# A change to a kernel

A Trainium2 kernel in raw Bass. Each change is traced through the code before it is run; then its result is given, and at the end why.

## The inputs

The reference program's inputs, by name, type and shape:

~~~text
x: float32 [32, 256, 256]
condB_t: float32 [32]
itok_B_34_63: int32 [32]
fside_Bx16xSxS_0: float32 [32, 16, 256, 256]
condB_dt: float32 [32]
condB_gatescore: float32 [32]
mask_Bx1xSxS_bk0: bool [32, 1, 256, 256]
L0_cond_W1: float32 [128, 512]
L0_cond_b1: float32 [512]
L0_cond_W2: float32 [512, 512]
L0_cond_b2: float32 [512]
L0_cond_Wsc: float32 [512, 256]
L0_cond_bsc: float32 [256]
L0_cond_Wsh: float32 [512, 256]
L0_cond_bsh: float32 [256]
L0_cond_gamma: float32 [256, 256]
L0_cond_beta: float32 [256, 256]
L0_cond_W_in: float32 [256, 256]
L0_cond_b_in: float32 [256]
L0_cond_W_out: float32 [256, 256]
L0_cond_b_out: float32 [256]
L1_cond_W_ada: float32 [256, 512]
L1_cond_b_ada: float32 [512]
L1_cond_Wq: float32 [256, 256]
L1_cond_bq: float32 [256]
L1_cond_Wk: float32 [256, 256]
L1_cond_bk: float32 [256]
L1_cond_Wv: float32 [256, 256]
L1_cond_bv: float32 [256]
L1_cond_Wo: float32 [256, 256]
L1_cond_bo: float32 [256]
L1_cond_W1: float32 [256, 1024]
L1_cond_b1: float32 [1024]
L1_cond_W2: float32 [1024, 256]
L1_cond_b2: float32 [256]
L1_cond_g2: float32 [256]
L1_cond_beta2: float32 [256]
L2_cond_A_grid: float32 [2, 256, 256]
L2_cond_B_grid: float32 [3, 256, 256]
L3_cond_Wq: float32 [256, 256]
L3_cond_bq: float32 [256]
L3_cond_Wk: float32 [256, 256]
L3_cond_bk: float32 [256]
L3_cond_Wv: float32 [256, 256]
L3_cond_bv: float32 [256]
L3_cond_Wo: float32 [256, 256]
L3_cond_bo: float32 [256]
L3_cond_W1: float32 [256, 1024]
L3_cond_b1: float32 [1024]
L3_cond_W2: float32 [1024, 256]
L3_cond_b2: float32 [256]
L3_cond_gamma1: float32 [256]
L3_cond_beta1: float32 [256]
L3_cond_gamma2: float32 [256]
L3_cond_beta2: float32 [256]
~~~

## The kernel

This version passes the check below. Parts that the changes do not touch are left out, as marked.

~~~python
import math
from collections import namedtuple
from contextlib import ExitStack
import numpy as np
import concourse.bass as bass
from concourse import mybir
F32 = mybir.dt.float32
F32R = mybir.dt.float32r
BF16 = mybir.dt.bfloat16
FP16 = mybir.dt.float16
U8 = mybir.dt.uint8
I32 = mybir.dt.int32
ALU = mybir.AluOpType
ACT = mybir.ActivationFunctionType
AX = mybir.AxisListType
# ... lines 16 to 26 left out
ROWS = {n: i for i, n in enumerate(("b_out", "bv1", "bo1", "b21", "bv3", "bo3", "b23"))}
SQUARE = {n: 8192 + 512 * i for i, n in enumerate(("W_in", "W_out", "o1", "o3", "q1", "k1", "v1", "q3", "k3", "v3"))}
PERIOD = 64
S3 = 160
def begin(layer, b):
# ... lines 32 to 38 stand in the diff
    "n1_tanh": -58, "n1_gate": -56, "win": -49, "win_out": -45,
# ... lines 40 to 121 stand in the diff
class Lane:
    def __init__(self, engine):
        self.op, self.passed = engine, {}
    def wait_ge(self, sem, value):
        if value > self.passed.get(sem.name, 0):
            self.passed[sem.name] = value
            self.op.wait_ge(sem, value)
def build(nc, A, OUT, scr, NB=32):
    starts = sorted((begin(layer, b) + 4 * n, layer, b, n) for b in range(NB) for layer in (1, 3) for n in range(8))
    units = [Unit(D, layer, b, n) for D, (_, layer, b, n) in enumerate(starts)]
    number = {(u.layer, u.b, u.n): u.D for u in units}
    due = {piece: {} for piece in P}
    for piece in P:
# ... lines 135 to 139 left out
    def at(t, piece):
        return due[piece].get(t, [])
    def unit_at(t, piece):
        return due[piece].get(t, [])
    def steps(t, piece, n, apart):
        return [(b, i) for i in range(n) for b in at(t - apart * i, piece)]
    with ExitStack() as ctx:
        def sb(name, shape, dt=F32):
            return ctx.enter_context(nc.sbuf_tensor(name, shape, dt))
        def sems(names):
            return [ctx.enter_context(nc.semaphore(n)) for n in names.split()]
        def units_of(name, n):
            return [sb(f"{name}{i}", [128, 512]) for i in range(n)]
        Wf = sb("Wf", [128, 4 * 2048 + len(SQUARE) * 512])
        ident = sb("ident", [128, 128])
# ... lines 155 to 161 left out
        caus = sb("caus", [128, 256])
        mh = sb("mh", [128, 2])
        hs, hb = sb("hs", [128, 2, 32]), sb("hb", [128, 2, 32])
        dtb, gtb = sb("dtb", [128, 32]), sb("gtb", [128, 32])
        MU = [sb(f"MU{i}", [128, 512], U8) for i in range(2)]
        MN = sb("MN", [128, 512], BF16)
        BT = [sb(f"BT{i}", [128, 1024]) for i in range(4)]
# ... lines 169 to 182 stand in the diff
        bF, bM, bT_ = bank[0:3]
        bS, bP, bV = bank[3:5], bank[5:7], bank[7]
        d_cols, d_t, d_it, d_wc0, d_wc1, d_wc2, d_wc3, d_bada, d_gb, d_win, d_wout, d_sq, d_rows, d_sc, d_scr = sems(
            "d_cols d_t d_it d_wc0 d_wc1 d_wc2 d_wc3 d_bada d_gb d_win d_wout d_sq d_rows d_sc d_scr")
        d_w1, d_w3, d_G, d_sten = sems("d_w1 d_w3 d_G d_sten")
        d_x, d_xn, d_ab = sems("d_x d_xn d_ab")
        d_m, d_bt, d_st, d_out = sems("d_m0 d_m1"), sems("d_bt0 d_bt1 d_bt2 d_bt3"), sems("d_st0 d_st1"), sems("d_out0 d_out1")
        g_const, g_zero, v_set, a_set, p_set, v_cf, v_mv = sems("g_const g_zero v_set a_set p_set v_cf v_mv")
        v_n1, p_n1, g_n1, a_n1, p_win, a_win = sems("v_n1 p_n1 g_n1 a_n1 p_win a_win")
        v_n2, p_n2, g_n2, a_n2, p_wout, g_xb = sems("v_n2 p_n2 g_n2 a_n2 p_wout g_xb")
# ... lines 193 to 201 stand in the diff
        p_c3, a_c3, p_o3, v_t, g_t, p_t4, a_t4, p_w3, a_w3, a_ge, p_w4, v_o = sems(
            "p_c3 a_c3 p_o3 v_t g_t p_t4 a_t4 p_w3 a_w3 a_ge p_w4 v_o")
# ... lines 204 to 206 left out
        def row2(name):
            a = ROWS[name] * 256
            return rows[:, a:a + 256].unsqueeze(1).broadcast_to([128, 2, 256])
        def v2(t):
            return t[:, :].rearrange("p (a n) -> p a n", a=2)
# ... lines 212 to 217 left out
        def half(t, i):
            return t[:, i * 256:i * 256 + 256]
# ... lines 220 to 225 left out
        CW = [*AA, *BB, QU[3], QH[3], KU[3]]
# ... lines 227 to 233 left out
        eh = z1[:, 320:384]
        adar, adab = z2[0:32, :], z3[0:32, :]
# ... lines 236 to 242 stand in the diff
        def width(layer, q):
            return 128 if layer == 3 and q == 0 else 256
        def front_bank(layer, b):
# ... lines 246 to 251 stand in the diff
            return bM if layer == 1 else bT_
        def stack_done(D):
            return 144 * (D // 4 + 1)
        def score_of(D, q):
            return 2 * D + q + 1
        def bias_of(D, q, h):
# ... lines 258 to 263 stand in the diff
            S.op.dma_start(cols[:, :], A["cols"]).then_inc(d_cols, 16)
            def conditioning(sem, a, z):
                for i in range(a, z):
                    S.op.dma_start(CW[i][:, :], A["wc"][:, i * 512:i * 512 + 512]).then_inc(sem, 16)
            def square(sem, first, last):
                a, z = SQUARE[first], SQUARE[last] + 512
                S.op.dma_start(Wf[:, a:z], A["wf"][:, a:z]).then_inc(sem, 16)
            conditioning(d_wc0, 0, 1)
            S.op.dma_start(ti, A["itok"].unsqueeze(0).broadcast_to([128, 32])).then_inc(d_it, 16)
            conditioning(d_wc1, 1, 5)
            S.op.dma_start(XT[:, :], A["xT"][0]).then_inc(d_x, 16)
# ... lines 275 to 281 left out
            S.op.dma_start(rows[:, :], A["rows"].unsqueeze(0).broadcast_to([128, len(ROWS) * 256])).then_inc(d_rows, 16)
            S.op.dma_start(X[0][:, :], A["x"][0]).then_inc(d_xn, 16)
            square(d_sq, "o1", "v3")
            S.op.dma_start(dtb[:, :], A["dt"].unsqueeze(0).broadcast_to([128, 32])).then_inc(d_sc, 16)
            S.op.dma_start(gtb[:, :], A["gate"].unsqueeze(0).broadcast_to([128, 32])).then_inc(d_sc, 16)
            q3 = lambda t: t.rearrange("p (a n) -> p a n", a=2)
            for t in ticks:
                for b in at(t, "scr"):
                    if b == 0:
                        S.wait_ge(v_set, 48)
                        S.op.dma_start(scr[:, :], adar).then_inc(d_scr, 16)
# ... lines 293 to 298 stand in the diff
                        S.wait_ge(v_o, 2 * (b - 5) + 2)
                        S.op.dma_start(X[b % 5][:, :], A["x"][b]).then_inc(d_xn, 16)
                for b in at(t, "ld_ab"):
                    S.wait_ge(d_scr, 16)
                    S.wait_ge(g_x1, 7 * (b - 1) + 6)
                    S.op.dma_start(AB[:, :], scr[b, :].unsqueeze(0).broadcast_to([128, 512])).then_inc(d_ab, 16)
                for b in at(t, "ld_mask"):
                    S.wait_ge(g_mn, b - 1)
# ... lines 307 to 313 left out
                for u in unit_at(t, "stack"):
                    if u.n % 2 == 0:
                        J, j, x = u.D // 2, u.n // 2, u.layer
# ... lines 317 to 351 left out
        def gpsimd():
            G = Lane(nc.gpsimd)
            G.op.memset(ident[:, :], 0.0).then_inc(g_const, 1)
            G.op.memset(caus[:, :], 0.0).then_inc(g_const, 1)
            G.wait_ge(g_const, 1)
            G.op.affine_select(out=ident[:, :], in_=ident[:, :], compare_op=ALU.not_equal, fill=1.0, base=0,
                               pattern=[[-1, 128]], channel_multiplier=1).then_inc(g_const, 1)
            G.wait_ge(g_const, 2)
            G.op.affine_select(out=caus[:, 128:256], in_=caus[:, 128:256], compare_op=ALU.is_ge, fill=NEG, base=0,
                               pattern=[[-1, 128]], channel_multiplier=1).then_inc(g_const, 1)
# ... lines 362 to 368 stand in the diff
                G.wait_ge(sem, n + 1)
# ... lines 370 to 377 left out
            def split_lo(t, x):
                for b in at(t, f"q{x}_lo"):
                    G.wait_ge(a_q[x], 3 * b + 3)
                    G.op.tensor_tensor(f32r(QU[x]), QU[x][:, :], QH[x][:, :], ALU.subtract).then_inc(g_q[x], 1)
# ... lines 382 to 400 stand in the diff
                    G.wait_ge(g_bt, 8 * b)
                    G.op.tensor_scalar(MN[:, :], MU[b % 2][:, :], NEG, None, ALU.mult).then_inc(g_mn, 1)
                for u in unit_at(t, "mask_add"):
                    if u.layer == 1:
                        k = 8 * u.b + u.n
                        G.wait_ge(d_bt[k % 4], 16 * (k // 4 + 1))
                        G.wait_ge(g_mn, u.b + 1)
                        G.op.tensor_tensor(v2(BT[k % 4]), v2(BT[k % 4]), MN[:, :].unsqueeze(1).broadcast_to([128, 2, 512]),
                                           ALU.add).then_inc(g_bt, 1)
# ... lines 410 to 472 left out
        def vector():
# ... lines 474 to 479 left out
            def wrap(e0, k, y, n):
                c1, c2 = 6.28125, 0.00193500518798828125
# ... lines 482 to 647 left out
            def attention(t):
                for q in range(2):
                    for u in unit_at(t, f"bias{q}"):
                        D, x, w = u.D, u.layer, width(u.layer, q)
                        V.wait_ge(p_score, score_of(D, q))
                        V.wait_ge(p_flip, head_of(D - 3, 1))
                        if x == 1:
                            k = 8 * u.b + u.n
                            V.wait_ge(g_bt, k + 1)
                        else:
                            V.wait_ge(g_const, 4)
                        for h in range(2):
# ... lines 660 to 663 left out
                                plus = caus[:, 128:256] if q == 0 else caus[:, :]
# ... lines 665 to 694 stand in the diff
                    all_stats(XT, sm1, v_n1, 10 * b)
# ... lines 696 to 698 left out
                for b in at(t, "n1_center"):
                    V.wait_ge(p_wout, b)
                    all_center(XT, sm1, v_n1)
# ... lines 702 to 739 left out
                    token_stats(x, smx, v_x1, 5 * b + 1)
# ... lines 741 to 748 stand in the diff
                    V.wait_ge(p_o1, b + 1)
# ... lines 750 to 767 left out
            def stencil(t):
                p, m, w1, low, r = *AA[0:4], bM
# ... lines 770 to 840 left out
        def scalar():
# ... lines 842 to 850 left out
            def attention(t):
                for q in range(2):
                    for u in unit_at(t, f"exp{q}"):
                        w = width(u.layer, q)
                        for h in range(2):
# ... lines 856 to 867 stand in the diff
            def token_norm(x, out, s, sem):
                for i in range(2):
                    S.op.activation(half(out, i), half(x, i), ACT.Identity, scale=s[:, i:i + 1],
                                    bias=s[:, 2 + i:3 + i]).then_inc(sem, 1)
            def to_cols(out, ps, sem, scale, bias):
# ... lines 873 to 879 stand in the diff
                        if b > 0:
                            for j in (4, 6):
                                D = number[x, b - 1, j]
                                S.wait_ge(d_st[D // 2 % 2], stack_done(D))
# ... lines 884 to 902 stand in the diff
                    S.wait_ge(v_n1, 10 * b + 9)
                    S.op.activation(bF[:, :], FU[:, :], ACT.Tanh).then_inc(a_n1, 1)
                for b in at(t, "win_out"):
                    S.wait_ge(v_set, 21)
                    S.wait_ge(p_win, b + 1)
                    to_cols(FY, bF, a_win, lambda m: 1.0, lambda m: col("b_in", m))
                for b in at(t, "n2_tanh"):
                    S.wait_ge(v_n2, 10 * b + 9)
                    S.op.activation(bF[:, :], FU[:, :], ACT.Tanh).then_inc(a_n2, 1)
                for b in at(t, "x1_norm"):
                    S.wait_ge(g_x1, 7 * b + 4)
# ... lines 914 to 920 stand in the diff
                    S.wait_ge(p_c1, b + 1)
                    S.op.activation(MC[:, :], bM[:, :], ACT.Copy).then_inc(a_c1, 1)
                for b in at(t, "m1_norm"):
                    S.wait_ge(g_m1, 5 * b + 4)
                    S.wait_ge(p_o1, b + 1)
# ... lines 926 to 931 stand in the diff
                    S.wait_ge(v_s, 17 * b)
                    to_cols(AA[g], wide_bank(1, b, g), a_w1, lambda m: 1.0, lambda m: col("bf1", 2 * g + m))
                for b in at(t, "w1_gelu"):
                    for g in range(4):
                        S.wait_ge(a_w1, 8 * b + 2 * g + 2)
                        S.op.activation(AA[g][:, :], AA[g][:, :], ACT.Gelu_apprx_sigmoid).then_inc(a_h1, 1)
                for b in at(t, "m3_norm"):
                    S.wait_ge(g_m3, 5 * b + 4)
                    S.wait_ge(d_out[b % 2], 16 * (b // 2))
# ... lines 941 to 957 stand in the diff
                    to_cols(BB[g], wide_bank(3, b, g), a_w3, lambda m: 1.0, lambda m: col("bf3", 2 * g + m))
                    if b == NB - 1:
                        gelu(b, g)
                for b in at(t, "w3_gelu"):
                    if b < NB - 1:
                        for g in range(4):
                            gelu(b, g)
        def tensor():
            T = Lane(nc.tensor)
            def small(ps, n_out, n_k, weight, rhs):
                for m in range(n_out):
                    for k in range(n_k):
                        last = T.op.matmul(ps[:, m * 32:m * 32 + 32], weight(k, m), rhs(k), start=(k == 0), stop=(k == n_k - 1))
# ... lines 971 to 990 left out
            def ada_rows():
                T.wait_ge(d_wc3, 32)
                T.wait_ge(v_set, 42)
                for k in range(2):
                    last = T.op.matmul(bP[0][0:32, :], hc[:, 8 + k, :], CW[9 + k][:, :], start=(k == 0), stop=(k == 1))
                last.then_inc(p_set, 1)
            def lin_T(ps, name, x):
                a = SQUARE[name]
                for m in range(2):
                    for k in range(2):
                        last = T.op.matmul(half(ps, m), Wf[:, a + k * 256 + m * 128:a + k * 256 + m * 128 + 128], half(x, k),
                                           start=(k == 0), stop=(k == 1))
                return last
            def lin_N(ps, name, x):
                a = SQUARE[name]
                for m in range(2):
                    for k in range(2):
                        last = T.op.matmul(half(ps, m), x[:, k * 256 + m * 128:k * 256 + m * 128 + 128],
                                           Wf[:, a + k * 256:a + k * 256 + 256], start=(k == 0), stop=(k == 1))
                return last
            def turn(ps, x):
                for d in range(2):
                    for s in range(2):
                        last = T.op.transpose(ps[:, d * 256 + s * 128:d * 256 + s * 128 + 128],
                                              x[:, s * 256 + d * 128:s * 256 + d * 128 + 128], ident[:, :])
                return last
            def widen(ps, x, w, g):
                for f in range(2):
                    for d in range(2):
                        c = w * 2048 + d * 1024 + (2 * g + f) * 128
                        last = T.op.matmul(half(ps, f), Wf[:, c:c + 128], half(x, d), start=(d == 0), stop=(d == 1))
                return last
            def narrow(ps, x, w, g):
                for f in range(2):
                    for q in range(2):
                        c = w * 2048 + (2 * g + f) * 256
                        last = T.op.matmul(half(ps, q), x[:, f * 256 + q * 128:f * 256 + q * 128 + 128], Wf[:, c:c + 256],
# ... lines 1028 to 1030 left out
            def attention(t):
                for q in range(2):
                    for u in unit_at(t, f"score{q}"):
                        D, et, w = u.D, u.n % 2, width(u.layer, q)
                        i = D // 2 % 2
                        k2 = Ks[i][0:96, et * 512:et * 512 + 512].rearrange("p (h k) -> p h k", h=2)
                        T.wait_ge(d_st[i], stack_done(D))
                        T.wait_ge(v_bias, bias_of(D - 1, q, 1))
                        T.op.matmul(bS[q][:, 0:2 * w].rearrange("p (h k) -> p h k", h=2),
                                    Qs[i][0:96, et * 256 + q * 128:et * 256 + q * 128 + 128], k2[:, :, 0:w],
                                    start=True, stop=True).then_inc(p_score, 1)
# ... lines 1042 to 1071 stand in the diff
                    T.wait_ge(d_sq, 16)
                    if x == 1:
# ... lines 1074 to 1076 left out
                    lin_T(front_bank(x, b), f"q{x}", H).then_inc(p_q[x], 1)
                for b in at(t, f"k{x}"):
                    T.wait_ge(a_q[x], 3 * b + 2)
                    lin_T(front_bank(x, b), f"k{x}", H).then_inc(p_k[x], 1)
# ... lines 1081 to 1087 left out
            for t in ticks:
# ... lines 1089 to 1111 left out
                for b in at(t, "wout"):
                    T.wait_ge(v_n2, 10 * b + 10)
                    T.wait_ge(d_wout, 16)
                    lin_N(bF, "W_out", FU).then_inc(p_wout, 1)
                    if b == 0:
                        warm(WARM["wout"])
                for b in at(t, "t1"):
                    T.wait_ge(g_x1, 7 * b + 6)
# ... lines 1120 to 1126 stand in the diff
                for b in at(t, "o1"):
                    T.wait_ge(a_c1, b + 1)
                    lin_N(bM, "o1", MC).then_inc(p_o1, 1)
                for b in at(t, "t2"):
                    T.wait_ge(a_m1, 2 * b + 2)
                    turn(bM, MC).then_inc(p_t2, 1)
# ... lines 1133 to 1145 left out
                for b in at(t, "s_mm"):
# ... lines 1147 to 1149 left out
                    for q, up, low in ((0, 1, 0), (1, 2, 3)):
                        for n, (k, w) in enumerate(((up, AA[1]), (low, AA[3]))):
                            last = T.op.matmul(half(bM, q), Gm[:, 128 * k:128 * k + 128], half(w, q), start=False,
                                               stop=(n == 1), skip_group_check=True)
                    last.then_inc(p_s, 1)
                for b in at(t, "t3"):
                    T.wait_ge(a_m3, 2 * b + 2)
                    T.wait_ge(v_o, 2 * (b - 2) + 2)
                    if b == NB - 1:
                        T.wait_ge(v_v[1], NB)
# ... lines 1160 to 1166 stand in the diff
                        T.wait_ge(v_v[3], NB - 1)
                        T.wait_ge(v_o, 2 * b)
                    else:
                        T.wait_ge(v_s, 17 * NB)
# ... lines 1171 to 1183 stand in the diff
                    if b < NB - 1:
                        T.wait_ge(a_w3, 8 * b + 2 * g)
                    else:
                        T.wait_ge(v_v[3], NB)
                        if g > 1:
                            T.wait_ge(a_w3, 8 * b + 2 * g - 2)
                    widen(wide_bank(3, b, g), TN, 2, g).then_inc(p_w3, 1)
# ... lines 1191 to 1223 left out
    G = np.zeros((256, 256), f)
# ... lines 1225 to 1257 left out
        "G": np.concatenate([_tiles(np.ascontiguousarray(G.T)), _tiles(np.ascontiguousarray(G2.T))], axis=1),
# ... lines 1259 to 1274 left out
~~~

## The check

Each version is built for the chip and then run in the instruction-level simulator with its race detector on. The run must end, and the outputs must be finite and agree with the reference within bounds. A version can fail by a data race, a semaphore race, a deadlock, NaN or inf, wrong values, a read of memory that it has not written, or a refusal by the build. The simulator fills memory that was never written with NaN and refuses most reads of bytes that still belong to an earlier tile.

## Change 1, to the kernel above

~~~diff
--- before.py
+++ after.py
@@ -32,7 +32,7 @@
     return PERIOD * b + (S3 if layer == 3 else 0)
 P = {
     "score0": -2, "score1": 0, "bias0": 1, "bias1": 3, "exp0": 3, "exp1": 6, "flip0": 7, "flip1": 7,
-    "high0": 8, "high1": 8, "low0": 10, "low1": 10, "pv0": 12, "pv1": 12, "pvn": 15,
+    "ev0": 8, "ev1": 10, "pv": 13, "cx": 14, "ct": 16, "pvn": 17,
     "ld_bt": -14, "mask_add": -9, "stack": -10,
     "ld_x": -103, "ld_xn": -34, "ld_ab": -34, "ld_mask": -109, "mask": -25,
     "n1_stats": -81, "n1_ones": -68, "n1_sum": -66, "n1_center": -65, "n1_rstd": -66, "n1_scale": -60,
@@ -40,82 +40,80 @@
     "n2_stats": -39, "n2_ones": -39, "n2_sum": -38, "n2_center": -36, "n2_rstd": -36, "n2_scale": -34,
     "n2_tanh": -31, "n2_gate": -31, "xb": -33, "wout": -30, "x1": -28, "x1_rstd": -25, "x1_norm": -25,
     "ada": -23, "t1": -21, "t1_out": -20, "x1_bo": -3, "q1": -19, "q1_out": -17, "q1_lo": -13,
-    "k1": -17, "k1_out": -13, "k1_lo": -10, "v1": -13, "v1_out": -9, "v1_hi": -5, "v1_sub": 7, "v1_mid": 8,
-    "v1_lo": 10,
-    "c1": 44, "c1_out": 45, "o1": 45, "m1": 47, "m1_rstd": 47, "m1_norm": 53, "m1_b": 71, "t2": 54, "t2_out": 54,
+    "k1": -17, "k1_out": -13, "k1_lo": -10, "v1": -13, "v1_out": -9,
+    "c1": 46, "c1_out": 46, "o1": 47, "m1": 49, "m1_rstd": 49, "m1_norm": 53, "m1_b": 71, "t2": 54, "t2_out": 54,
     "w1": 57, "w1_out": 58, "w1_gelu": 66, "w2": 68, "f1": 74,
     "s_pm": 74, "s_b": 82, "s_r": 74, "s_rp": 79, "s_re": 91, "s_ha": 83, "s_w": 91, "s_ab": 92, "s_row": 92,
     "s_mm": 95, "s_f": 104,
     "ld_w1": -24, "ld_sten": -46, "ld_w3": -277, "coefs": -21,
     "film_a": -72, "film": -62, "adas": -57, "scr": -48,
     "m3": -41, "m3_rstd": -41, "m3_norm": -35, "t3": -34, "t3_out": -33, "y3": -25, "q3": -30, "q3_out": -25,
-    "q3_lo": -24, "k3": -25, "k3_out": -24, "k3_lo": -14, "v3": -22, "v3_out": -19, "v3_hi": -4, "v3_sub": 1,
-    "v3_mid": 9, "v3_lo": 10, "c3": 45, "c3_out": 45, "o3": 46, "m4": 49, "m4_rstd": 50, "m4_norm": 52, "m4_b": 65,
+    "q3_lo": -24, "k3": -25, "k3_out": -24, "k3_lo": -14, "v3": -22, "v3_out": -19,
+    "c3": 46, "c3_out": 46, "o3": 47, "m4": 49, "m4_rstd": 50, "m4_norm": 52, "m4_b": 65,
     "t4": 53, "t4_out": 54, "w3": 55, "w3_out": 57, "w3_gelu": 67, "w4": 69, "out": 75, "st_out": 77,
 }
 LATE = {
     "m3", "m3_rstd", "m3_norm", "t3", "t3_out", "y3", "q3", "q3_out", "q3_lo", "k3", "k3_out", "k3_lo", "v3",
-    "v3_out", "v3_hi", "v3_sub", "v3_mid", "v3_lo", "c3", "c3_out", "o3", "m4", "m4_rstd", "m4_norm", "m4_b", "t4",
+    "v3_out", "c3", "c3_out", "o3", "m4", "m4_rstd", "m4_norm", "m4_b", "t4",
     "t4_out", "w3", "w3_out", "w3_gelu", "w4", "out", "st_out",
 }
 ATTENTION = {
-    "score0", "score1", "bias0", "bias1", "exp0", "exp1", "flip0", "flip1", "high0", "high1", "low0", "low1",
-    "pv0", "pv1", "pvn", "ld_bt", "mask_add", "stack",
+    "score0", "score1", "bias0", "bias1", "exp0", "exp1", "flip0", "flip1", "ev0", "ev1",
+    "pv", "cx", "ct", "pvn", "ld_bt", "mask_add", "stack",
 }
 OWN = {
     -2: {
         "score0_3": -22, "score1_3": -20, "bias0_3": -21, "bias1_3": -18, "exp0_3": -17, "exp1_3": -14,
-        "flip0_3": -13, "flip1_3": -13, "high0_3": -11, "high1_3": -11, "low0_3": -11, "low1_3": -11, "pv0_3": -6,
-        "pv1_3": -6, "pvn_3": -4, "stack_3": -37, "m3": -55, "m3_rstd": -48, "m3_norm": -45, "t3": -45, "t3_out": -43,
+        "flip0_3": -13, "flip1_3": -13, "ev0_3": -11, "ev1_3": -11,
+        "pv_3": -6, "cx_3": -5, "ct_3": -4, "pvn_3": -3, "stack_3": -37, "m3": -55, "m3_rstd": -48, "m3_norm": -45, "t3": -45, "t3_out": -43,
         "y3": -29, "q3": -41, "q3_out": -37, "q3_lo": -32, "k3": -37, "k3_out": -36, "k3_lo": -30, "v3": -29,
-        "v3_out": -22, "v3_hi": -22, "v3_sub": -21, "v3_mid": -16, "v3_lo": -14, "c3": 51, "c3_out": 112, "o3": 121,
+        "v3_out": -22, "c3": 51, "c3_out": 112, "o3": 121,
         "m4": 141, "m4_rstd": 145, "m4_norm": 150, "m4_b": 282, "t4": 153, "t4_out": 155, "w3": 159, "w3_out": 162,
         "w3_gelu": 393, "w4": 558, "out": 663, "st_out": 1000,
     },
     -1: {
         "score0_3": 96, "score1_3": 97, "bias0_3": 99, "bias1_3": 99, "exp0_3": 100, "exp1_3": 100, "flip0_3": 101,
-        "flip1_3": 101, "high0_3": 103, "high1_3": 103, "low0_3": 103, "low1_3": 103, "pv0_3": 106, "pv1_3": 106,
-        "pvn_3": 110, "stack_3": 611, "c1": 43, "c1_out": 46, "o1": 47, "m1": 50, "m1_rstd": 51, "m1_norm": 55,
+        "flip1_3": 101, "ev0_3": 103, "ev1_3": 103, "pv_3": 106, "cx_3": 108, "ct_3": 109, "pvn_3": 110, "stack_3": 611, "c1": 46, "c1_out": 47, "o1": 48, "m1": 50, "m1_rstd": 51, "m1_norm": 55,
         "m1_b": 82, "t2": 57, "t2_out": 60, "w1": 61, "w1_out": 65, "w1_gelu": 71, "w2": 77, "f1": 83, "s_pm": 83,
         "s_b": 91, "s_r": 85, "s_rp": 86, "s_ha": 93, "s_w": 93, "s_ab": 93, "s_row": 93, "s_f": 98, "m3": -54,
         "m3_rstd": -48, "m3_norm": 18, "t3": 32, "t3_out": 52, "y3": 229, "q3": 54, "q3_out": 54, "q3_lo": 59,
-        "k3": 57, "k3_out": 76, "k3_lo": 76, "v3": 77, "v3_out": 81, "v3_hi": 85, "v3_sub": 90, "v3_mid": 102,
-        "v3_lo": 239, "c3": 151, "c3_out": 160, "o3": 279, "m4": 440, "m4_rstd": 503, "m4_norm": 507, "m4_b": 638,
+        "k3": 57, "k3_out": 76, "k3_lo": 76, "v3": 77, "v3_out": 81,
+        "c3": 151, "c3_out": 160, "o3": 279, "m4": 440, "m4_rstd": 503, "m4_norm": 507, "m4_b": 638,
         "t4": 578, "t4_out": 635, "w3": 638, "w3_out": 742, "w3_gelu": 910, "w4": 653, "out": 885, "st_out": 1135,
     },
     0: {
         "score0_1": 5, "score1_1": 7, "bias0_1": 7, "bias1_1": 9, "exp0_1": 10, "exp1_1": 11, "flip0_1": 11,
-        "flip1_1": 11, "high0_1": 13, "high1_1": 14, "low0_1": 14, "low1_1": 14, "pv0_1": 15, "pv1_1": 16,
-        "pvn_1": 18, "ld_bt_1": -2, "mask_add_1": 7, "stack_1": 5, "ld_x": -343, "ld_xn": -75, "ld_ab": -31,
+        "flip1_1": 11, "ev0_1": 13, "ev1_1": 14, "pv_1": 16, "cx_1": 17, "ct_1": 18, "pvn_1": 19, "ld_bt_1": -2, "mask_add_1": 7, "stack_1": 5, "ld_x": -343, "ld_xn": -75, "ld_ab": -31,
         "ld_mask": -78, "mask": -37, "n1_stats": -306, "n1_ones": -206, "n1_sum": -175, "n1_center": -70,
         "n1_rstd": -63, "n1_scale": -61, "n1_gate": -52, "win": -47, "win_out": -39, "n2_sum": -39, "n2_center": -39,
         "n2_rstd": -39, "n2_scale": -39, "n2_tanh": -39, "n2_gate": -38, "xb": -67, "wout": -33, "x1": -33,
         "x1_rstd": -31, "x1_norm": -31, "ada": -27, "t1": -26, "t1_out": -26, "x1_bo": 26, "q1": -26, "q1_out": -26,
-        "q1_lo": -25, "k1": -26, "k1_out": -26, "k1_lo": -16, "v1": -25, "v1_out": -16, "v1_hi": -9, "v1_sub": 8,
-        "v1_mid": 12, "v1_lo": 15, "c1": 46, "c1_out": 46, "o1": 47, "m1": 51, "m1_rstd": 56, "m1_norm": 59,
+        "q1_lo": -25, "k1": -26, "k1_out": -26, "k1_lo": -16, "v1": -25, "v1_out": -16,
+        "c1": 48, "c1_out": 48, "o1": 49, "m1": 51, "m1_rstd": 56, "m1_norm": 59,
         "m1_b": 72, "t2": 59, "t2_out": 59, "w1": 59, "w1_out": 59, "w1_gelu": 69, "w2": 72, "f1": 80, "s_pm": 86,
         "s_b": 88, "s_r": 88, "s_rp": 90, "s_re": 95, "s_ha": 95, "s_w": 96, "s_ab": 97, "s_row": 98, "s_mm": 100,
         "s_f": 105, "m3": -52, "m3_rstd": -52, "m3_norm": -51, "t3": -51, "t3_out": -47, "y3": -31, "q3": -38,
-        "q3_out": -38, "q3_lo": -30, "k3": -37, "k3_out": -31, "k3_lo": -25, "v3": -30, "v3_out": -25, "v3_hi": -20,
-        "v3_sub": 0, "v3_mid": 4, "c3": 44, "m4": 47, "m4_rstd": 47, "t4": 54, "w3_gelu": 66, "out": 76, "st_out": 84,
+        "q3_out": -38, "q3_lo": -30, "k3": -37, "k3_out": -31, "k3_lo": -25, "v3": -30, "v3_out": -25,
+        "c3": 46, "t4": 54, "w3_gelu": 66, "out": 76, "st_out": 84,
     },
     1: {
-        "score0_1": 1, "score1_1": 3, "bias0_1": 3, "exp0_1": 6, "flip0_1": 11, "flip1_1": 11, "high0_1": 12,
-        "high1_1": 12, "low0_1": 14, "low0_3": 9, "low1_1": 14, "pv0_1": 15, "pv1_1": 15, "pvn_1": 18, "ld_bt_1": -16,
+        "score0_1": 1, "score1_1": 3, "bias0_1": 3, "exp0_1": 6, "flip0_1": 11, "flip1_1": 11, "ev0_1": 12,
+        "ev1_1": 14, "pv_1": 15, "cx_1": 16, "ct_1": 17, "pvn_1": 18, "ld_bt_1": -16,
         "mask_add_1": 1, "stack_1": -13, "stack_3": -9, "ld_x": -72, "ld_xn": -57, "ld_ab": -28, "ld_mask": -62,
         "mask": -16, "n1_ones": -80, "n1_sum": -78, "n1_rstd": -75, "n1_tanh": -56, "win": -55, "win_out": -53,
         "n2_stats": -51, "n2_ones": -50, "n2_sum": -47, "n2_center": -43, "n2_rstd": -43, "n2_scale": -38,
         "n2_tanh": -33, "n2_gate": -33, "xb": -29, "x1_rstd": -26, "x1_norm": -24, "ada": -21, "t1": -18,
         "t1_out": -18, "x1_bo": 5, "q1": -17, "q1_out": -16, "q1_lo": -10, "k1": -11, "k1_out": -11, "k1_lo": -3,
-        "v1": -10, "v1_hi": -4, "v1_sub": 0, "v1_mid": 0, "v1_lo": 15, "m1": 48, "m1_rstd": 49, "m1_norm": 52,
+        "v1": -10, "m1": 48, "m1_rstd": 49, "m1_norm": 52,
         "m1_b": 55, "t2": 56, "t2_out": 58, "w1": 59, "w1_out": 64, "w1_gelu": 70, "w2": 72, "f1": 78, "s_pm": 80,
         "s_r": 80, "s_rp": 88, "s_ha": 97, "s_w": 100, "s_ab": 101, "s_row": 106, "s_mm": 106, "s_f": 108,
-        "m3_rstd": -35, "y3": 0, "q3_lo": -25, "k3_out": -23, "k3_lo": -7, "v3_hi": -19, "v3_sub": -18, "v3_mid": -14,
-        "v3_lo": -10, "m4_b": 71, "out": 77,
+        "m3_rstd": -35, "y3": 0, "q3_lo": -25, "k3_out": -23, "k3_lo": -7,
+        "m4_b": 71, "out": 77,
     },
 }
+SPLIT = {}
 def place(piece, b, NB, layer=""):
-    return OWN.get(b - NB, OWN.get(b, {})).get(piece + layer, P[piece])
+    return OWN.get(b - NB, OWN.get(b, {})).get(piece + layer, SPLIT.get(piece + layer, P[piece]))
 WARM = {"start": 24, "c1": 12, "adas": 12, "win": 6, "n2_ones": 16, "wout": 24, "v1": 18, "flip": 4,
         "v3": 16, "o3": 14}
 Unit = namedtuple("Unit", "D layer b n")
@@ -169,14 +167,14 @@
         Qs = [sb(f"Qs{i}", [128, 512], F32R) for i in range(2)]
         Ks = [sb(f"Ks{i}", [128, 1024], F32R) for i in range(2)]
         PB = units_of("PB", 6)
-        PH = [sb(f"PH{i}", [128, 512], FP16) for i in range(4)]
-        PO = [sb(f"PO{i}", [128, 512], FP16) for i in range(4)]
-        VP = {x: sb(f"VP{x}", [128, 2 * 16 * 52], BF16) for x in (1, 3)}
+        PT = units_of("PT", 6)
+        VW = {x: sb(f"VW{x}", [128, 2 * 16 * 32]) for x in (1, 3)}
+        ET = [sb(f"ET{i}", [128, 256]) for i in range(2)]
         mx = {x: sb(f"mx{x}", [128, 32]) for x in (1, 3)}
-        rd = sb("rd", [128, 128])
-        XT, FU, FY, AB, H1, MC, MB, HB, TC, TN = (sb(n, [128, 512]) for n in (
-            "XT", "FU", "FY", "AB", "H1", "MC", "MB", "HB", "TC", "TN"))
+        rd = sb("rd", [128, 16])
+        XT, FU, AB, H1, HB, TN = (sb(n, [128, 512]) for n in ("XT", "FU", "AB", "H1", "HB", "TN"))
         X, Y3, AA, BB = units_of("X", 5), units_of("Y3", 2), units_of("AA", 4), units_of("BB", 4)
+        FY, MB, MC = XT, TN, AA[3]
         QU, QH, KU, KH, CX = ({x: sb(f"{n}{x}", [128, 512]) for x in (1, 3)} for n in ("QU", "QH", "KU", "KH", "CX"))
         sm1, sm2, smx, smm, sme, sm3, smt = (sb(n, [128, 16]) for n in ("sm1", "sm2", "smx", "smm", "sme", "sm3", "smt"))
         bank = [ctx.enter_context(nc.psum_tensor(f"bank{i}", [128, 512], F32)) for i in range(8)]
@@ -193,9 +191,9 @@
         v_x1, g_x1, a_x1, p_t1, a_t1, a_m1, a_m3, a_m4 = sems("v_x1 g_x1 a_x1 p_t1 a_t1 a_m1 a_m3 a_m4")
         p_q, a_q, g_q = ({x: sems(f"{n}{x}")[0] for x in (1, 3)} for n in ("p_q", "a_q", "g_q"))
         p_k, a_k, g_k = ({x: sems(f"{n}{x}")[0] for x in (1, 3)} for n in ("p_k", "a_k", "g_k"))
-        p_v, v_v, a_v, g_v = ({x: sems(f"{n}{x}")[0] for x in (1, 3)} for n in ("p_v", "v_v", "a_v", "g_v"))
-        g_mn, g_bt, p_score, v_bias, a_exp, p_flip, a_high, v_low, p_pv, v_pvn = sems(
-            "g_mn g_bt p_score v_bias a_exp p_flip a_high v_low p_pv v_pvn")
+        p_v, v_v = ({x: sems(f"{n}{x}")[0] for x in (1, 3)} for n in ("p_v", "v_v"))
+        g_mn, g_bt, p_score, v_bias, a_exp, p_flip, a_ev, v_ev, p_pv, a_cx, p_ct, v_pvn = sems(
+            "g_mn g_bt p_score v_bias a_exp p_flip a_ev v_ev p_pv a_cx p_ct v_pvn")
         p_c1, a_c1, p_o1, v_m1, g_m1, p_t2, a_t2, p_w1, a_w1, a_h1, p_w2, v_f1 = sems(
             "p_c1 a_c1 p_o1 v_m1 g_m1 p_t2 a_t2 p_w1 a_w1 a_h1 p_w2 v_f1")
         g_s, v_s, d_row, p_s, v_m3, g_m3, p_t3, a_t3 = sems("g_s v_s d_row p_s v_m3 g_m3 p_t3 a_t3")
@@ -236,7 +234,7 @@
         ang0 = [Y3[0][:, 32 * j:32 * j + 32] for j in range(3)]
         ang12 = [Y3[0][:, 96 + 64 * j:96 + 64 * j + 64] for j in range(3)]
         th1, th2 = Y3[0][:, 288:416], Y3[0][:, 416:480]
-        sA1, sB1, sB2, sCE = TC, TN, CX[3], Y3[1]
+        sA1, sB1, sB2, sCE = PT[5], TN, CX[3], Y3[1]
         pi2 = math.pi / 2
         def blocks(layer):
             return [(0, 0), (0, 1), (1, 1)] if layer == 3 else [(0, 0), (0, 1), (1, 0), (1, 1)]
@@ -246,6 +244,8 @@
             return bF if layer == 1 or b == NB - 1 else bT_
         def tail_bank(b):
             return bT_ if b < NB - 1 else bM
+        def turned(b):
+            return BB[3] if b < NB - 1 else AA[3]
         def wide_bank(layer, b, g):
             if b == NB - 1:
                 return ((bM, bF) if layer == 1 else (bF, bM))[g % 2]
@@ -258,6 +258,10 @@
             return 4 * D + 2 * q + h + 1
         def head_of(D, h):
             return 2 * D + h + 1
+        def flipped(D, h):
+            return PT[(2 * D + h) % 6]
+        def flipped_free(D):
+            return (D - 3) // 2 + 1
         def loads():
             S = Lane(nc.sync)
             S.op.dma_start(tv[:, 0, :], A["t"].unsqueeze(0).broadcast_to([128, 32])).then_inc(d_t, 16)
@@ -293,6 +297,7 @@
                 for b in at(t, "ld_x"):
                     if b > 0:
                         S.wait_ge(v_n1, 10 * (b - 1) + 6)
+                        S.wait_ge(v_n2, 10 * (b - 1) + 6)
                         S.op.dma_start(XT[:, :], A["xT"][b]).then_inc(d_x, 16)
                 for b in at(t, "ld_xn"):
                     if b > 0:
@@ -362,7 +367,7 @@
             for x in (*Ks, *Qs):
                 G.op.memset(f32(x), 0.0).then_inc(g_zero, 1)
             for x in (1, 3):
-                G.op.memset(VP[x][:, :], 1.0).then_inc(g_zero, 1)
+                G.op.memset(VW[x][:, :], 1.0).then_inc(g_zero, 1)
             G.wait_ge(v_set, 2)
             def rstd(v, out, sem, n):
                 G.op.tensor_scalar(out, v, -1.0, EPS, ALU.mult, ALU.add).then_inc(sem, 1)
@@ -382,19 +387,6 @@
                 for b in at(t, f"k{x}_lo"):
                     G.wait_ge(a_k[x], 3 * b + 3)
                     G.op.tensor_tensor(f32r(KU[x]), KU[x][:, :], KH[x][:, :], ALU.subtract).then_inc(g_k[x], 1)
-                H = H1 if x == 1 else HB
-                for b in at(t, f"v{x}_sub"):
-                    for s in range(2):
-                        vs = VP[x][:, s * 832:s * 832 + 832].rearrange("p (h c) -> p h c", c=52)
-                        us = half(H, s).rearrange("p (h d) -> p h d", d=16)
-                        G.wait_ge(a_v[x], 4 * b + s + 1)
-                        G.op.tensor_tensor(us, us, vs[:, :, 0:16], ALU.subtract).then_inc(g_v[x], 1)
-                for b in at(t, f"v{x}_lo"):
-                    for s in range(2):
-                        vs = VP[x][:, s * 832:s * 832 + 832].rearrange("p (h c) -> p h c", c=52)
-                        us = half(H, s).rearrange("p (h d) -> p h d", d=16)
-                        G.wait_ge(a_v[x], 4 * b + s + 3)
-                        G.op.tensor_tensor(vs[:, :, 32:48], us, vs[:, :, 16:32], ALU.subtract).then_inc(g_v[x], 1)
             for t in ticks:
                 for b in at(t, "mask"):
                     G.wait_ge(d_m[b % 2], 16 * (b // 2 + 1))
@@ -665,30 +657,24 @@
                             V.op.tensor_tensor_reduce(PB[(2 * D + q) % 6][:, h * 256:h * 256 + w], bS[q][:, h * w:h * w + w],
                                                       plus, -1.0, 3.0e38, ALU.add, ALU.min,
                                                       mx[x][:, c:c + 1]).then_inc(v_bias, 1)
-                for h in range(2):
-                    for u in unit_at(t, f"low{h}"):
-                        i, w = (2 * u.D + h) % 4, 128 * len(blocks(u.layer))
-                        V.wait_ge(a_high, head_of(u.D, h))
-                        V.wait_ge(p_pv, head_of(u.D - 2, h))
-                        V.op.tensor_tensor(PO[i][:, 0:w], bP[h][:, 0:w], PH[i][:, 0:w], ALU.subtract).then_inc(v_low, 1)
+                for u in unit_at(t, "ev1"):
+                    w = 128 * len(blocks(u.layer))
+                    V.wait_ge(p_flip, head_of(u.D, 1))
+                    V.wait_ge(p_pv, flipped_free(u.D))
+                    V.op.tensor_copy(flipped(u.D, 1)[:, 0:w], bP[1][:, 0:w]).then_inc(v_ev, 1)
                 for u in unit_at(t, "pvn"):
                     if u.n % 2 == 1:
                         J, j, x = u.D // 2, u.n // 2, u.layer
-                        pv = bV[:, :].rearrange("p (g c) -> p g c", c=64)
-                        V.wait_ge(p_pv, head_of(u.D, 1))
-                        V.wait_ge(v_pvn, 3 * J)
-                        V.op.reciprocal(pv[:, :, 49:50], pv[:, :, 48:49]).then_inc(v_pvn, 1)
-                        V.op.tensor_reduce(rd[:, :].rearrange("p (g d) -> p g d", d=16),
-                                           pv[:, :, 0:48].rearrange("p g (k d) -> p g d k", k=3), AX.X,
-                                           ALU.add).then_inc(v_pvn, 1)
-                        V.wait_ge(v_pvn, 3 * J + 2)
+                        pv = half(bV, J % 2).rearrange("p (a h c) -> p a h c", a=4, c=32)
+                        r = rd[:, 8 * (J % 2):8 * (J % 2) + 8].rearrange("p (a h) -> p a h", a=4)
+                        V.wait_ge(p_ct, J + 1)
+                        V.op.reciprocal(r, pv[:, :, :, 16]).then_inc(v_pvn, 1)
+                        V.wait_ge(v_pvn, 2 * J + 1)
                         V.wait_ge(p_c1 if x == 1 else p_c3, u.b)
                         V.op.tensor_tensor(
                             CX[x][:, :].rearrange("p (a c) -> p a c", a=4)[:, :, 32 * j:32 * j + 32]
                             .rearrange("p a (h d) -> p a h d", h=2),
-                            rd[:, :].rearrange("p (a h d) -> p a h d", a=4, h=2),
-                            pv[:, :, 49].rearrange("p (a h) -> p a h", a=4).unsqueeze(3).broadcast_to([128, 4, 2, 16]),
-                            ALU.mult).then_inc(v_pvn, 1)
+                            pv[:, :, :, 0:16], r.unsqueeze(3).broadcast_to([128, 4, 2, 16]), ALU.mult).then_inc(v_pvn, 1)
             def front(t):
                 for b in at(t, "n1_stats"):
                     V.wait_ge(d_x, 16 * (b + 1))
@@ -741,8 +727,13 @@
             def values(t, x):
                 for b in at(t, f"v{x}_out"):
                     V.wait_ge(p_v[x], b + 1)
-                    V.op.tensor_tensor(v2(H1 if x == 1 else HB), v2(front_bank(x, b)), row2(f"bv{x}"),
-                                       ALU.add).then_inc(v_v[x], 1)
+                    V.wait_ge(g_zero, 6)
+                    if b > 0:
+                        V.wait_ge(p_pv, number[x, b - 1, 7] // 2 + 1)
+                    V.op.tensor_tensor(
+                        VW[x][:, :].rearrange("p (k h c) -> p k h c", k=2, c=32)[:, :, :, 0:16],
+                        front_bank(x, b)[:, :].rearrange("p (k h d) -> p k h d", k=2, d=16),
+                        row2(f"bv{x}").rearrange("p k (h d) -> p k h d", d=16), ALU.add).then_inc(v_v[x], 1)
             def middle(t):
                 for b in at(t, "m1"):
                     x = X[b % 5]
@@ -856,12 +847,17 @@
                             c, o = 4 * u.n + 2 * q + h, PB[(2 * u.D + q) % 6][:, h * 256:h * 256 + w]
                             S.wait_ge(v_bias, bias_of(u.D, q, h))
                             S.op.activation(o, o, ACT.Exp, scale=-1.0, bias=mx[u.layer][:, c:c + 1]).then_inc(a_exp, 1)
-                for h in range(2):
-                    for u in unit_at(t, f"high{h}"):
-                        i, w = (2 * u.D + h) % 4, 128 * len(blocks(u.layer))
-                        S.wait_ge(p_flip, head_of(u.D, h))
-                        S.wait_ge(p_pv, head_of(u.D - 2, h))
-                        S.op.activation(PH[i][:, 0:w], bP[h][:, 0:w], ACT.Copy).then_inc(a_high, 1)
+                for u in unit_at(t, "ev0"):
+                    w = 128 * len(blocks(u.layer))
+                    S.wait_ge(p_flip, head_of(u.D, 0))
+                    S.wait_ge(p_pv, flipped_free(u.D))
+                    S.op.activation(flipped(u.D, 0)[:, 0:w], bP[0][:, 0:w], ACT.Copy).then_inc(a_ev, 1)
+                for u in unit_at(t, "cx"):
+                    if u.n % 2 == 1:
+                        J = u.D // 2
+                        S.wait_ge(p_pv, J + 1)
+                        S.wait_ge(p_ct, J - 1)
+                        S.op.activation(ET[J % 2][:, :], half(bV, J % 2), ACT.Copy).then_inc(a_cx, 1)
             def gelu(b, g):
                 S.wait_ge(a_w3, 8 * b + 2 * g + 2)
                 S.op.activation(BB[g][:, :], BB[g][:, :], ACT.Gelu).then_inc(a_ge, 1)
@@ -873,7 +869,6 @@
                 for m in range(2):
                     S.op.activation(half(out, m), half(ps, m), ACT.Identity, scale=scale(m), bias=bias(m)).then_inc(sem, 1)
             def project(t, x):
-                H = H1 if x == 1 else HB
                 for n, U, hi, p, a, s in (("q", QU[x], QH[x], p_q[x], a_q[x], 0.25), ("k", KU[x], KH[x], p_k[x], a_k[x], 1.0)):
                     for b in at(t, f"{n}{x}_out"):
                         S.wait_ge(p, b + 1)
@@ -884,19 +879,6 @@
                         to_cols(U, front_bank(x, b), a, lambda m: s, lambda m: col(f"b{n}{x}", m))
                         S.wait_ge(a, 3 * b + 2)
                         S.op.activation(f32r(hi), U[:, :], ACT.Copy).then_inc(a, 1)
-                for b in at(t, f"v{x}_hi"):
-                    S.wait_ge(v_v[x], b + 1)
-                    S.wait_ge(g_zero, 6)
-                    if b > 0:
-                        S.wait_ge(p_pv, head_of(number[x, b - 1, 7], 1))
-                    for s in range(2):
-                        vs = VP[x][:, s * 832:s * 832 + 832].rearrange("p (h c) -> p h c", c=52)
-                        S.op.activation(vs[:, :, 0:16], half(H, s).rearrange("p (h d) -> p h d", d=16), ACT.Copy).then_inc(a_v[x], 1)
-                for b in at(t, f"v{x}_mid"):
-                    for s in range(2):
-                        vs = VP[x][:, s * 832:s * 832 + 832].rearrange("p (h c) -> p h c", c=52)
-                        S.wait_ge(g_v[x], 4 * b + s + 1)
-                        S.op.activation(vs[:, :, 16:32], half(H, s).rearrange("p (h d) -> p h d", d=16), ACT.Copy).then_inc(a_v[x], 1)
             for t in ticks:
                 attention(t)
                 for b in at(t, "n1_tanh"):
@@ -914,7 +896,7 @@
                     token_norm(X[b % 5], X[b % 5], smx, a_x1)
                 for b in at(t, "t1_out"):
                     S.wait_ge(p_t1, b + 1)
-                    S.wait_ge(g_v[1], 4 * b)
+                    S.wait_ge(p_v[1], b)
                     S.op.activation(H1[:, :], bF[:, :], ACT.Copy).then_inc(a_t1, 1)
                 project(t, 1)
                 for b in at(t, "c1_out"):
@@ -926,6 +908,7 @@
                     token_norm(X[b % 5], MC, smm, a_m1)
                 for b in at(t, "t2_out"):
                     S.wait_ge(p_t2, b + 1)
+                    S.wait_ge(p_w3, 4 * (b - 2))
                     to_cols(MB, bM, a_t2, lambda m: col("g2", m), lambda m: col("beta2", m))
                 for b, g in steps(t, "w1_out", 4, 2):
                     S.wait_ge(p_w1, 4 * b + g + 1)
@@ -941,17 +924,20 @@
                     token_norm(X[b % 5], Y3[b % 2], sm3, a_m3)
                 for b in at(t, "t3_out"):
                     S.wait_ge(p_t3, b + 1)
-                    S.wait_ge(g_v[3], 4 * b)
+                    S.wait_ge(p_v[3], b)
                     to_cols(HB, front_bank(3, b), a_t3, lambda m: col("ga1", m), lambda m: col("be1", m))
                 project(t, 3)
                 for b in at(t, "c3_out"):
                     S.wait_ge(p_c3, b + 1)
-                    S.op.activation(TC[:, :], tail_bank(b)[:, :], ACT.Copy).then_inc(a_c3, 1)
+                    if b < NB - 1:
+                        S.wait_ge(p_w4, 4 * b)
+                    S.op.activation(turned(b)[:, :], tail_bank(b)[:, :], ACT.Copy).then_inc(a_c3, 1)
                 for b in at(t, "m4_norm"):
                     S.wait_ge(g_t, 6 * b + 4)
-                    token_norm(Y3[b % 2], TC, smt, a_m4)
+                    token_norm(Y3[b % 2], turned(b), smt, a_m4)
                 for b in at(t, "t4_out"):
                     S.wait_ge(p_t4, b + 1)
+                    S.wait_ge(p_w1, 4 * min(b + 3, NB))
                     to_cols(TN, tail_bank(b), a_t4, lambda m: col("ga2", m), lambda m: col("be2", m))
                 for b, g in steps(t, "w3_out", 4, 2):
                     S.wait_ge(p_w3, 4 * b + g + 1)
@@ -1042,30 +1028,37 @@
                 for h in range(2):
                     for u in unit_at(t, f"flip{h}"):
                         T.wait_ge(a_exp, bias_of(u.D, 1, h))
-                        T.wait_ge(v_low, head_of(u.D - 1, h))
+                        T.wait_ge(v_ev if h else a_ev, u.D)
                         for c, (k, q) in enumerate(blocks(u.layer)):
                             last = T.op.transpose(bP[h][:, c * 128:c * 128 + 128],
                                                   PB[(2 * u.D + q) % 6][:, h * 256 + k * 128:h * 256 + k * 128 + 128], ident[:, :])
                         last.then_inc(p_flip, 1)
                         if u.layer == 1 and u.b == 0:
                             warm(WARM["flip"])
-                for h in range(2):
-                    for u in unit_at(t, f"pv{h}"):
-                        D, x, j, et = u.D, u.layer, u.n // 2, u.n % 2
-                        head, i = 8 * et + 2 * j + h, (2 * D + h) % 4
-                        T.wait_ge(g_v[x], 4 * u.b + 4)
-                        T.wait_ge(v_low, head_of(D, h))
-                        if et == 0:
-                            T.wait_ge(v_pvn, 3 * (D // 2 - 1) + 3)
+                for u in unit_at(t, "pv"):
+                    if u.n % 2 == 1:
+                        J, x, j = u.D // 2, u.layer, u.n // 2
+                        T.wait_ge(v_v[x], u.b + 1)
+                        T.wait_ge(a_ev, u.D + 1)
+                        T.wait_ge(v_ev, u.D + 1)
+                        T.wait_ge(v_pvn, 2 * (J - 1) + 2)
+                        for k in range(2):
+                            q = 128 if k == 1 and x == 3 else 0
+                            for s in range(4):
+                                et, h = s // 2, s % 2
+                                v = (k * 16 + 8 * et + 2 * j + h) * 32
+                                last = T.op.matmul(half(bV, J % 2)[32 * s:32 * s + 32, q:256], VW[x][:, v:v + 32],
+                                                   flipped(u.D - 1 + et, h)[:, k * 256:k * 256 + 256 - q],
+                                                   start=(k == 0), stop=(k == 1), tile_position=(0, 32 * s))
+                        last.then_inc(p_pv, 1)
+                for u in unit_at(t, "ct"):
+                    if u.n % 2 == 1:
+                        J = u.D // 2
+                        T.wait_ge(a_cx, J + 1)
                         for q in range(2):
-                            ks = [(c, k) for c, (k, qq) in enumerate(blocks(x)) if qq == q]
-                            o = (q * 4 + et * 2 + h) * 64
-                            for n, (c, k) in enumerate(ks):
-                                vv = VP[x][:, (k * 16 + head) * 52:(k * 16 + head) * 52 + 49]
-                                T.op.matmul(bV[:, o:o + 49], PH[i][:, c * 128:c * 128 + 128], vv, start=(n == 0), stop=False)
-                                last = T.op.matmul(bV[:, o:o + 49], PO[i][:, c * 128:c * 128 + 128], vv, start=False,
-                                                   stop=(n == len(ks) - 1))
-                        last.then_inc(p_pv, 1)
+                            last = T.op.transpose(half(bV, J % 2)[:, q * 128:q * 128 + 128], ET[J % 2][:, q * 128:q * 128 + 128],
+                                                  ident[:, :])
+                        last.then_inc(p_ct, 1)
             def project(t, x):
                 H = H1 if x == 1 else HB
                 for b in at(t, f"q{x}"):
@@ -1120,7 +1113,7 @@
                     turn(bF, X[b % 5]).then_inc(p_t1, 1)
                 project(t, 1)
                 for b in at(t, "c1"):
-                    T.wait_ge(v_pvn, 3 * (number[1, b, 7] // 2) + 3)
+                    T.wait_ge(v_pvn, 2 * (number[1, b, 7] // 2) + 2)
                     if b > 0:
                         T.wait_ge(v_s, 17 * (b - 1) + 17)
                     turn(bM, CX[1]).then_inc(p_c1, 1)
@@ -1160,7 +1153,7 @@
                     turn(front_bank(3, b), Y3[b % 2]).then_inc(p_t3, 1)
                 project(t, 3)
                 for b in at(t, "c3"):
-                    T.wait_ge(v_pvn, 3 * (number[3, b, 7] // 2) + 3)
+                    T.wait_ge(v_pvn, 2 * (number[3, b, 7] // 2) + 2)
                     if b < NB - 2:
                         T.wait_ge(v_v[3], b + 2)
                     elif b == NB - 2:
@@ -1171,13 +1164,13 @@
                     turn(tail_bank(b), CX[3]).then_inc(p_c3, 1)
                 for b in at(t, "o3"):
                     T.wait_ge(a_c3, b + 1)
-                    lin_N(tail_bank(b), "o3", TC).then_inc(p_o3, 1)
+                    lin_N(tail_bank(b), "o3", turned(b)).then_inc(p_o3, 1)
                     if b == NB - 1:
                         T.wait_ge(v_v[3], NB)
                         warm(WARM["o3"], bF)
                 for b in at(t, "t4"):
                     T.wait_ge(a_m4, 2 * b + 2)
-                    turn(tail_bank(b), TC).then_inc(p_t4, 1)
+                    turn(tail_bank(b), turned(b)).then_inc(p_t4, 1)
                 for b, g in steps(t, "w3", 4, 2):
                     T.wait_ge(d_w3, 16)
                     T.wait_ge(a_t4, 2 * b + 2)
~~~

### Trace

1. Hunks in diff order.
- Tables: `high/low/v_hi/v_sub/v_mid/v_lo` go; `ev0, ev1, pv, cx, ct` arrive; `SPLIT` is empty.
- Buffers: `PH`, `PO`, `VP`, `TC` go; `PT` (6), `VW`, `ET` arrive; `FY, MB, MC = XT, TN, AA[3]`; `rd` shrinks; `sA1` becomes `PT[5]`.
- Semaphores: `a_ev v_ev a_cx p_ct` replace `a_high v_low a_v g_v`.
- Helpers: `turned`, `flipped`, `flipped_free`.
- Sync: `ld_x` gains a `v_n2` wait.
- GpSimd: memset of `VW`; the value split is removed.
- Vector: `ev1`, new `pvn`, new `v_out`.
- Scalar: `ev0`, `cx`; new waits in `t1_out`, `t2_out`, `t3_out`, `c3_out`, `t4_out`.
- Tensor: new `pv`, `ct`; `v_pvn` counts become two per pair.

2. Space. Per partition the removals are 4096+4096 (PH, PO), 6656 (VP), 8192 (four tiles) and 448 (rd), 23488 bytes. Additions are 12288+8192+2048 = 22528. The total falls.

3. `PT` slots. `flipped` is `PT[(2D+h)%6]`, so unit D reuses unit D-3. `flipped_free(D)` gives -1 at D=0, 0 at D=2, 1 at D=3 and 4 and 2 at D=5. D=3 needs unit 0, pair 0, count 1; D=5 needs unit 2, pair 1, count 2. Correct. D=2 h=1 first hits `PT[5]`, the old `sA1`. Its setup use is unprinted apart from the name, and `coefs` stands at tick -21. `ev1` of D=2 follows `p_flip`, `a_exp`, `v_bias` and `g_bt`, which cover Tensor, Scalar, Vector and GpSimd work of earlier ticks. No reuse fault appears in the printed lines.

4. `bP` reuse. `flip` of D waits `v_ev if h else a_ev` for D, meaning D units evacuated. Each of `ev0` and `ev1` increments once per unit. They read different banks, `bP[0]` and `bP[1]`, so Scalar and Vector do not collide there.

5. `pv` shapes. Layer 1 blocks are (0,0),(0,1),(1,0),(1,1); k=0 reads columns 0:256 and k=1 reads 256:512. Layer 3 has three blocks; k=1 gives q=128, reads 256:384 and writes output columns 128:256. `VW[...][:, v:v+32]` is 128×32, and output partitions are 32s to 32s+31 with column tile 32s, matching. Both operands are F32, output columns ≤256.

6. Does `start=(k==0)` in four interleaved groups clear another group's bits? The Trainium skill's PSUM page says the clear covers the bank times the quadrants written, and groups in different quadrants are independent. Each s owns one quadrant, and its k=1 follows its k=0 with no other start there. The numbers are sound. k=0 covers all 256 columns of all 128 partitions, so `cx` reads written data.

7. `bV` collisions across engines. `pv` of J waits `v_pvn` 2J, so all `pvn` of J-1 are done. `cx` waits `p_pv` J+1, `ct` waits `a_cx` J+1, `pvn` waits `p_ct` J+1. One chain, no overlap, although two halves share a bank. `ET[J%2]` is rewritten by `cx` only after `p_ct` J-1, that is after `ct` of J-2.

8. `pvn` layout. After `ct`, column q*128+32s+c with s=2et+h; `a` = 2q+et, column 16 is the sum of exponentials through the ones in `VW`. `CX` column is a*128+32j+16h+d, i.e. head 8et+2j+h. Correct. Each pair adds two increments; the multiply waits 2J+1, covering the reciprocal. Only one PSUM input. `c1` waits 2*(number//2)+2, which matches.

9. `VW` writes. `v_out` waits `g_zero` 6 (four Ks/Qs memsets and two VW) and, for b>0, `p_pv` of the last pair of b-1. `pv` waits `v_v` b+1. H1 and HB are now read by projections only; `p_v[x] >= b` covers q, k and v, as Tensor matmuls complete in order.

10. `FY = XT`. `win_out` writes after `p_win`, whose matmul reads FU; the original `ld_x` already treated XT as free at `v_n1` +6. The added `v_n2` +6 gives the same for FY. Could sync stall in a cycle? For middle b, `ld_x` at 64b-103 waits a step at about 64b-100. Vector's biases before that need stacks eleven ticks earlier, already issued. For b=2, `ld_x` is tick 25 and `n2_center` of b=1 tick 21; first-batch stacks at 21 serve biases through 29. No cycle.

11. `MB = TN`. Order is t2(b+2), t4(b), t2(b+3). `t2_out` waits `p_w3` 4(b-2), so w3 of b-3 is complete. `t4_out` waits `p_w1` 4*min(b+3, NB), so w1 of b+2 is complete. For b=31 both are bounded by 128. At the end, t2_out(31) is tick 2044 and w3(28) ends near 2013; t4(29) is 2069, after w1(31).

12. `MC = AA[3]`. The stencil's `low` is AA[3], read by `s_mm`. `c1` waits `v_s` 17*(b-1)+17 and `c1_out` waits `p_c1`, so the old stencil is finished. `w1_out` for g=3 follows t2 on Tensor. The setup use as `CW[3]` precedes on Tensor too.

13. `turned`. BB[3] is read last by w4 of b-1, and `c3_out` waits `p_w4` 4b. The w4 increments are left out; 69 to 75 fits four steps two ticks apart, but that count is unproved. For b=31, AA[3] is used after `v_s` 17*NB through c3. w3 of g=3 comes after t4 on Tensor, so BB[3] is not overwritten early.

14. Attention timing. `ev1` of D at 10+4n needs pv of the pair ending at D-2, tick 5+4n; that needs `pvn` at 1+4n. With b=0: 14, 8, 3. With b=31 layer 3: 103, 98, 94. `flip` at 7+4n needs `ev1` of D-1 at 6+4n. Each queue is consistent, and no cycle forms.

15. Weighing. The riskiest new access is the stacked use of AA[3] as MC, closed by the `v_s` wait at `c1`. What remains uncertain is the unprinted setup aliases and the `p_w4` count. No failure follows from the printed lines, so the forecast is a pass.

Verdict before the run: it passes the check (chance of passing: 75 in 100).

### Result

The version passed the check.

## Why change 1 passed

A near version failed with a data race:

~~~text
PsumBankConflict: PSUM bank conflict (core 0): DVE READ(bank7) and the earlier PE WRITE(bank7) both use PSUM bank 7, partitions 0-31, and nothing orders them: the earlier instruction is PE instruction #11437 and engine DVE is only synchronized with PE instructions through #11426.
Prior Instruction I-42040 :  PE Matmult wait:S[v_pvn]>=498 out=[dt.float32@bank7_set:[[512, 32], [1, 256]]] in=[dt.float32@PT4_set:[[512, 128], [1, 256]], dt.float32@VW3_set+128:[[1024, 128], [1, 32]]] start_tensor_calc=True stop_tensor_calc=False tile_size=(128, 32) tile_position=(0, 0) 
[cut]
~~~

From that version to this one:

~~~diff
--- before.py
+++ after.py
@@ -1042,5 +1042,5 @@
                         T.wait_ge(a_ev, u.D + 1)
                         T.wait_ge(v_ev, u.D + 1)
-                        T.wait_ge(v_pvn, 2 * (J - 2) + 2)
+                        T.wait_ge(v_pvn, 2 * (J - 1) + 2)
                         for k in range(2):
                             q = 128 if k == 1 and x == 3 else 0
~~~

The place where the near version breaks is `bV`. It is bank 7, and `half(bV, J % 2)` gives consecutive pairs different columns of that one bank. The Trainium skill's PSUM page says that two engines on one bank and 32-partition quadrant must be kept apart, even at different addresses. Double-buffering by halves therefore cannot overlap PE writes with DVE reads.

The line that keeps it right is `T.wait_ge(v_pvn, 2 * (J - 1) + 2)`. Each pair's `pvn` increments twice, so pair J starts only after both bank reads of pair J-1. Then `p_pv`, `a_cx` and `p_ct` order PE, Scalar, PE and DVE on the bank.

The near version has `2 * (J - 2) + 2`. Its message shows `wait:S[v_pvn]>=498`, which gives J = 250; `PT4` fits, since D = 501 and (2*500) % 6 = 4. That count covers the pairs through 248 only. Pair 249's `pvn` may then still read the other half while PE #11437 writes partitions 0-31. DVE is ordered with PE only through #11426, likely the `ct` of pair 249. The message names a DVE read without its instruction, so pair 249 is likely. In this version the wait is 500, which includes pair 249's multiply. The rule comes from the message and the skill page; neither version was run on a chip.

The trace in hindsight. Step 7 decided it: it derives `v_pvn` 2J from the `pv` wait, follows `p_pv`, `a_cx` and `p_ct`, and notes that the two halves share a bank. The near version's fault is exactly that wait set one pair short. Step 13's `p_w4` count, step 10's reader of FU and the setup aliases in steps 3 and 12 rested on left-out lines. The pass settles these doubts for the simulator run only. Step 15 named AA[3] as the riskiest access, while the near version shows bank 7 failing when its wait is one pair short.

To carry over. When a change double-buffers two halves of one PSUM bank between engines, check that the writer waits for the previous user of the bank, not merely the previous user of its half.
